# A change to a kernel

A Trainium2 kernel in raw Bass. Each change is traced through the code before it is run; then its result is given, and at the end why.

## The kernel

This version passes the check below. Parts that the changes do not touch are left out, as marked.

~~~python
from contextlib import ExitStack
import concourse.bass as bass
from concourse import mybir
F32 = mybir.dt.float32
F32R = mybir.dt.float32r
BF16 = mybir.dt.bfloat16
I16 = mybir.dt.int16
ALU = mybir.AluOpType
ACT = mybir.ActivationFunctionType
AX = mybir.AxisListType
P = 128
MAGIC = 12582912.0
QMAX = 127.0
CLIP = 1e-5
def decoder_layer(nc, x, ctx_in, w_qkva, gamma, Wq, Wkv, null_kv, Wout, ln_scale, ln_bias,
                  w_gate, w_up, w_down, out):
    B, N, D = x.shape
    MK, CTX = ctx_in.shape[1:]
    INNER = Wq.shape[1]
    DH = null_kv.shape[1]
    H = INNER // DH
    FI = w_gate.shape[0]
    T = B * N // P
    TB = N // P
    KD = D // P
    GT = 4
    GN = GT * P
    NG = T // GT
    HC = INNER // P
    J = MK + 1
    HB = H // 2
    CC = CTX // P
    FC = FI // P
    BM = B * MK
# ... lines 35 to 37 left out
    with ExitStack() as stack:
        def sbuf(name, shape, dt=F32):
            return stack.enter_context(nc.sbuf_tensor(name, shape, dt))
        def sem(name):
            return stack.enter_context(nc.semaphore(name))
        psum = stack.enter_context(nc.psum_tensor("psum", [P, 8, 512], F32))
        def bank(b, n=512):
            return psum[:, b, 0:n]
        def banks(b, n):
            return psum[:, b:b + n, :]
        xs = sbuf("xs", [P, T, D])
        VW = sbuf("VW", [P, B, HC, D])
        NR = P
# ... lines 51 to 93 left out
        with ExitStack() as early:
            region_w = early.enter_context(nc.sbuf_tensor("region_w", [P, KD * B * H * MK], F32))
            region_a = early.enter_context(nc.sbuf_tensor("region_a", [P, GT * D + 4 * KD * GN], F32))
            w1hi = early.enter_context(nc.sbuf_tensor("w1hi", [P, KD, 3 * D], F32R))
            w1lo = early.enter_context(nc.sbuf_tensor("w1lo", [P, KD, 3 * D], F32R))
            xT1hi = early.enter_context(nc.sbuf_tensor("xT1hi", [P, 2, KD, GN], F32R))
            xT1lo = early.enter_context(nc.sbuf_tensor("xT1lo", [P, 2, KD, GN], F32R))
            region_b = early.enter_context(nc.sbuf_tensor("region_b", [P, 2048 + 9216], F32))
# ... lines 102 to 107 left out
        def carve(region, spec):
            views, at = {}, 0
            for name, n in spec:
                views[name] = region[:, at:at + n]
                at += n
            assert at <= region.shape[1], (at, region.shape)
            return views
        GD = GT * D
# ... lines 116 to 129 left out
        wv = f["wv"].rearrange("p (k n) -> p k n", k=CC)
# ... lines 131 to 133 left out
        ctxThi = xT1hi_flat[:, 0:CC * BM].rearrange("p (k n) -> p k n", k=CC)
        kvwhi = xT1hi_flat[:, CC * BM:].rearrange("p (r k n) -> p r k n", r=2, k=CC)
        kvwlo = xT1lo_flat[:, 0:CC * BM].rearrange("p (r k n) -> p r k n", r=2, k=CC)
        ctxTlo = xT1lo_flat[:, CC * BM:].rearrange("p (k n) -> p k n", k=CC)
        kvT = f["kvT"].rearrange("p (r n) -> p r n", r=4)
        yTs = f["kvT"].rearrange("p (t d) -> p t d", t=GT)
        COPIED = 5
        WHOLE = 4
        def slot_of(h):
            return h - h % 4 + 2 * (h % 2) + (h % 4) // 2
        vw_flat = VW[:, :, :, :].rearrange("p b c n -> p (b c n)")
        wk = vw_flat[:, 0:CC * INNER].rearrange("p (k n) -> p k n", k=CC)
        wqT = vw_flat[:, CC * INNER:CC * INNER + HC * D].rearrange("p (c n) -> p c n", c=HC)
        xn1 = [a["xn"].rearrange("p (t d) -> p t d", t=GT),
               vw_flat[:, B * HC * D - GD:].rearrange("p (t d) -> p t d", t=GT)]
        WN = FI * D // P
# ... lines 150 to 175 left out
        wk_loaded = sem("wk_loaded")
        wv_loaded = sem("wv_loaded")
        null_loaded = sem("null_loaded")
        ln_loaded = sem("ln_loaded")
        FFN_LOADS = (16 * KD, 16 * KD, 16 * FC)
# ... lines 181 to 196 left out
        q_psum = sem("q_psum")
        sig_ready = sem("sig_ready")
        hid_done = sem("hid_done")
        y1_done = sem("y1_done")
        yT_psum = sem("yT_psum")
        yT_copied = sem("yT_copied")
        x1_done = sem("x1_done")
        st2_done = sem("st2_done")
        mv2_done = sem("mv2_done")
        ve2_done = sem("ve2_done")
        rstd2_done = sem("rstd2_done")
        nmr2_done = sem("nmr2_done")
        ctxT_psum = sem("ctxT_psum")
# ... lines 210 to 234 left out
        wscale_done = sem("wscale_done")
# ... lines 236 to 297 left out
        def positive(value):
            return not isinstance(value, int) or value > 0
        def registers(eng, *values):
            return [value if isinstance(value, int) else eng.to_reg(value) for value in values]
        def exists(n, count):
            return not isinstance(n, int) or 0 <= n < count
        def upto(n, count):
            return min(n, count) if isinstance(n, int) else n
        def filling(n):
            return isinstance(n, int) and 0 <= n < 5
        late_pairs = VW[:, :, HC // 2:, :].rearrange("p b c n -> p b (c n)")
        wsum = VW[:, B - 1, HC - 1, :]
        def e_of(t):
            return late_pairs[:, 2 * t:2 * t + 2, 0:HB * J] if t < 2 else \
                e2[:, t % 2, :].rearrange("p (r n) -> p r n", r=2)
        def p_of(t):
            return p2[:, 1 - t % 2, :]
        def score_bank(t):
            return 6 if t < 2 else 0
        def gate_bank(n):
            return 4 if n < T - 2 else 0
        def nh_of(t):
            return nh_end if t >= T - 6 and t % 2 == 0 else nh3
        def half(n):
            return n >> 1
        def batch(n):
            b = n >> (TB.bit_length() - 1)
            return b if isinstance(b, int) else b.with_bounds(min_val=0, max_val=B - 1)
        def groups(step):
            for g in range(-2, NG + 2):
                step(g, g % 2)
        def steps(step):
            for n in range(T):
                step(n, n % 4)
        block = stack.enter_context(nc.Block())
        @block.sync
        def _(sp):
            def load_by_columns(i, w):
                for k in range(w.shape[1] // P):
                    at = k * w.shape[0]
                    sp.dma_start(raw[i][:, at:at + w.shape[0]].rearrange("p (o c) -> p o c", c=P),
                                 w[:, k * P:(k + 1) * P].rearrange("(o p) c -> p o c", p=P)).then_inc(ffn_loaded[i], 16)
            def weight_T(i, wT):
                sp.wait_ge(tern_ready, i + 1)
                sp.dma_start_transpose(wT[:, :, :].rearrange("p k (o c) -> p (k o) c", c=P), tern[i]).then_inc(wT_ready[i], 16)
            sp.dma_start(xs[:, GT * 0:GT * 1, :], x_t[:, GT * 0:GT * 1, :]).then_inc(x_loaded[0], 16)
            sp.dma_start(w1, w_qkva.rearrange("(k p) n -> p k n", p=P)) \
                .then_inc(w1_loaded, 16)
            sp.dma_start(gcol[:, :], gamma.rearrange("(k p) -> p k", p=P),
                 allow_slow_non_contiguous=True) \
                .then_inc(gcol_loaded, 16)
            sp.dma_start(xs[:, GT * 1:GT * 2, :], x_t[:, GT * 1:GT * 2, :]).then_inc(x_loaded[1], 16)
            sp.dma_start(xs[:, GT * 2:GT * 3, :], x_t[:, GT * 2:GT * 3, :]).then_inc(x_loaded[2], 16)
            load_by_columns(0, w_gate)
            load_by_columns(1, w_up)
            sp.dma_start(xs[:, GT * 3:, :], x_t[:, GT * 3:, :]).then_inc(x_loaded[3], 16)
            load_by_columns(2, w_down)
            sp.dma_start(ctx_raw, ctx_in.rearrange("b m c -> (b m) c").rearrange("(r p) c -> p r c", p=P)) \
# ... lines 356 to 358 left out
            sp.dma_start(wk, Wkv[:, 0:INNER].rearrange("(k p) n -> p k n", p=P)) \
                .then_inc(wk_loaded, 16)
            for i in range(2):
                sp.dma_start(nulls[0:DH, i:i + 1], null_kv[i].rearrange("(d o) -> d o", o=1)) \
                    .then_inc(null_loaded, 16)
                sp.dma_start(nulls[DH:P, i:i + 1], null_kv[i].rearrange("(d o) -> d o", o=1)) \
                    .then_inc(null_loaded, 16)
            sp.dma_start(wv, Wkv[:, INNER:2 * INNER].rearrange("(k p) n -> p k n", p=P)) \
                .then_inc(wv_loaded, 16)
            sp.dma_start(wout, Wout.rearrange("(c p) n -> p c n", p=P)) \
                .then_inc(wout_loaded, 16)
            sp.dma_start(ls_bc[:, :], ln_scale.rearrange("(o d) -> o d", o=1).broadcast_to([P, D])) \
                .then_inc(ln_loaded, 16)
            sp.dma_start(lb_bc[:, :], ln_bias.rearrange("(o d) -> o d", o=1).broadcast_to([P, D])) \
                .then_inc(ln_loaded, 16)
            weight_T(0, wgT)
            weight_T(1, wuT)
            weight_T(2, wdT)
            def transpose_h(t):
                sp.wait_ge(nh_ready, t + 1)
                if t > 1:
                    sp.wait_ge(down_psum, t - 1)
                sp.dma_start_transpose(nhT3[t % 2], nh_of(t)).then_inc(nhT_ready[t % 2], 16)
            def transpose_z(t):
                sp.wait_ge(n3_ready, t + 1)
                if t > 1:
                    sp.wait_ge(up_psum, t - 1)
                sp.dma_start_transpose(nT3[:, t % 2, :, :], n3[:, t % 2, :]).then_inc(nT_ready[t % 2], 16)
            def store(t):
                sp.wait_ge(x3_done, t + 1)
                sp.dma_start(out_t[:, t, :], xs[:, t, :]).then_inc(stored, 16)
            def stages2_3(n, u4):
                if n == T - 1:
                    transpose_z(n - 3)
                if exists(n - 6, T):
                    transpose_h(n - 6)
                if n < T - 1 and exists(n - 3, T):
                    transpose_z(n - 3)
                if n < T - 1 and exists(n - 7, T):
                    store(n - 7)
# ... lines 399 to 414 left out
            store(T - 1)
            sp.wait_ge(stored, 16 * T)
        @block.gpsimd
        def _(pool):
# ... lines 419 to 430 left out
            def rounded(i):
                pool.wait_ge(wrecip_done, 1)
                pool.tensor_scalar(raw[i], raw[i], wrecip[:, (2, 3, 0)[i]:(2, 3, 0)[i] + 1], MAGIC, ALU.mult, ALU.add) \
                    .then_inc(magic_added, 1)
                pool.wait_ge(magic_added, i + 1)
                pool.tensor_scalar(raw[i], raw[i], 1.0, -MAGIC, ALU.mult, ALU.add).then_inc(round_done, 1)
            def split_context():
                pool.wait_ge(q_psum, NG)
                pool.wait_ge(ctxT_ready, 1)
                pool.tensor_copy(ctxThi, ctxT).then_inc(ctxT_hi_ready, 1)
                pool.wait_ge(ctxT_hi_ready, 1)
                pool.tensor_tensor(ctxTlo, ctxT, ctxThi.bitcast(F32), ALU.subtract).then_inc(ctxT_lo_ready, 1)
            def split_kvw(i):
                w = (wk if i < HC else wv)[:, :, (i % HC) * P:(i % HC + 1) * P]
                pool.wait_ge(wk_loaded if i < HC else wv_loaded, 16)
                if i > WHOLE + 1:
                    pool.wait_ge(fT_psum, i - 1)
                pool.tensor_copy(kvwhi[:, i % 2, :, :], w).then_inc(kvw_hi, 1)
                pool.wait_ge(kvw_hi, i - WHOLE + 1)
                pool.tensor_tensor(kvwlo[:, i % 2, :, :], w, kvwhi[:, i % 2, :, :].bitcast(F32), ALU.subtract) \
                    .then_inc(kvw_ready, 1)
            def stage1(g, u):
                if exists(g + 2, NG):
                    pool.wait_ge(pw_in_set, 2 * (g + 2) + 2)
                    pool.tensor_tensor(pw_out[:, :], pw_in[:, :], expo[:, :], ALU.pow).then_inc(pw_done, 1)
                if g == NG:
                    split_context()
                if exists(g - 2, NG):
                    pool.wait_ge(ve2_done, g - 1)
                    pool.tensor_tensor(rstd2[:, (g - 2) * GT:(g - 1) * GT], ve2[:, :], expo[:, 0:GT], ALU.pow) \
                        .then_inc(rstd2_done, 1)
                if exists(g - 1, COPIED):
                    pool.wait_ge(yT_copied, g)
                    rows = xs[:, (g - 1) * GT:g * GT, :]
                    pool.tensor_tensor(rows, rows, yTs, ALU.add).then_inc(x1_done, 1)
                if isinstance(g, int) and g == NG - 2:
                    pool.wait_ge(null_loaded, 64)
                    pool.tensor_scalar(nulls_neg[:, :], nulls[:, :], -1.0, 0.0, ALU.mult, ALU.add) \
                        .then_inc(nulls_negated, 1)
                    rounded(0)
                    rounded(1)
                if isinstance(g, int) and g == NG - 1:
                    rounded(2)
# ... lines 474 to 481 left out
            pool.wait_ge(wout_loaded, 16)
            pool.tensor_tensor(wsum, wout[:, 0, :], wout[:, 1, :], ALU.add).then_inc(wout_summed, 1)
            for pair in range(2, HC):
                pool.wait_ge(wout_summed, pair - 1)
                pool.tensor_tensor(wsum, wsum, wout[:, pair, :], ALU.add).then_inc(wout_summed, 1)
            split_kvw(HC + 5)
            def add_output(t):
                v = t % 2
                pool.wait_ge(y2_ready, t + 1)
                pool.tensor_tensor(y2[:, v, :], y2[:, v, :], ls_bc[:, :], ALU.mult).then_inc(y2_scaled, 1)
                pool.wait_ge(y2_scaled, t + 1)
                pool.tensor_tensor(y2[:, v, :], y2[:, v, :], lb_bc[:, :], ALU.add).then_inc(y2_biased, 1)
                pool.wait_ge(y2_biased, t + 1)
                pool.tensor_tensor(xs[:, t, :], xs[:, t, :], y2[:, v, :], ALU.add).then_inc(x2_done, 1)
            def probabilities(t):
                v = t % 2
# ... lines 498 to 500 left out
                if t < 2:
                    if t == 1:
                        pool.wait_ge(kvw_ready, 2 * HC - WHOLE)
                    for hh in range(2):
                        heads = slice(hh * HB, (hh + 1) * HB)
                        pool.tensor_tensor(p_of(t).rearrange("p (h j) -> p h j", j=MK)[:, heads, :],
                                           e_of(t)[:, hh, :].rearrange("p (h j) -> p h j", j=J)[:, :, 0:MK],
                                           rden[:, v, heads].unsqueeze(2).broadcast_to([P, HB, MK]), ALU.mult) \
                            .then_inc(*((p_ready, 1) if hh == 1 else (p_first, 1)))
                else:
                    e = e2[:, v, :].rearrange("p (h j) -> p h j", j=J)
# ... lines 512 to 514 left out
            def cast_h(t):
                pool.wait_ge(hq_done, t + 1)
                if t == T - 6:
                    pool.wait_ge(xT2_psum, T // 2)
                elif t > T - 6:
                    pool.wait_ge(nhT_ready[t % 2], 16 * (t // 2))
                elif t > 0:
                    pool.wait_ge(nhT_ready[(t - 1) % 2], 16 * ((t - 1) // 2 + 1))
                pool.tensor_copy(nh_of(t), nq3).then_inc(nh_ready, 1)
            def deviation4(t):
                u = t % 2
                pool.wait_ge(mv4_done, t + 1)
                if t > 1:
                    pool.wait_ge(z_ready, t - 1)
                pool.tensor_scalar(sc4[:, u, 0:1], mv4[:, u, 1:2], 1e-5, None, ALU.add).then_inc(ve4_done, 1)
                pool.wait_ge(ve4_done, t + 1)
                pool.tensor_tensor(sc4[:, u, 1:2], sc4[:, u, 0:1], expo[:, 0:1], ALU.pow).then_inc(rstd4_done, 1)
                pool.wait_ge(rstd4_done, t + 1)
                pool.tensor_scalar(sc4[:, u, 2:3], mv4[:, u, 0:1], sc4[:, u, 1:2], -1.0, ALU.mult, ALU.mult) \
                    .then_inc(nmr4_done, 1)
            def deviation3(t):
                u = t % 2
                pool.wait_ge(mv3_done, t + 1)
                pool.tensor_scalar(sc3[:, u, 0:1], mv3[:, u, 1:2], 1e-6, None, ALU.add).then_inc(ve3_done, 1)
                pool.wait_ge(ve3_done, t + 1)
                pool.tensor_tensor(sc3[:, u, 1:2], sc3[:, u, 0:1], expo[:, 0:1], ALU.pow).then_inc(rstd3_done, 1)
                pool.wait_ge(rstd3_done, t + 1)
                pool.tensor_scalar(sc3[:, u, 2:3], mv3[:, u, 0:1], sc3[:, u, 1:2], -1.0, ALU.mult, ALU.mult) \
                    .then_inc(nmr3_done, 1)
            def quantise_z(t):
                v = t % 2
                pool.wait_ge(qr_done, t + 1)
                pool.tensor_scalar(z3[:, v, :], z3[:, v, :], qr[:, v, 1:2], MAGIC, ALU.mult, ALU.add) \
                    .then_inc(zq_done, 1)
                pool.wait_ge(zq_done, t + 1)
                if t > 1:
                    pool.wait_ge(nT_ready[v], 16 * (t // 2))
                pool.tensor_scalar(n3[:, v, :], z3[:, v, :], 1.0, -MAGIC, ALU.mult, ALU.add).then_inc(n3_ready, 1)
            def stages2_3(n, u4):
                if exists(n - 1, T):
# ... lines 555 to 586 left out
        @block.scalar
        def _(act):
            act.preload_act_table(ACT.Sigmoid)
            def absum_of(i):
                act.wait_ge(ffn_loaded[i], FFN_LOADS[i])
                act.activation(tern[i], raw[i], ACT.Abs, accum_out=absum[:, i:i + 1]).then_inc(absum_done, 1)
            def stage1(g, u):
                v = 1 - u
                if exists(g - 1, COPIED):
                    act.wait_ge(yT_psum, g)
                    if positive(g - 1):
                        act.wait_ge(x1_done, g - 1)
                    act.activation(yTs, banks(6, 2).rearrange("p b (t d) -> p (b t) d", d=D), ACT.Copy) \
                        .then_inc(yT_copied, 1)
                if exists(g, NG):
                    act.wait_ge(a_psum, g + 1)
                    if positive(2 * g):
                        act.wait_ge(hid_done, 2 * g)
                    if positive(g - 1):
                        act.wait_ge(y1_done, g - 1)
                    act.activation(hid[:, u, :, :], banks(2, 2), ACT.Sigmoid).then_inc(sig_ready, 1)
                if exists(g + 1, NG):
                    act.wait_ge(xT1_psum, g + 2)
                    if positive(g):
                        act.wait_ge(q_psum, g)
                    act.activation(xT1hi[:, v, :, :], banks(0, 2), ACT.Copy).then_inc(xT1_hi, 1)
                if exists(g + 2, NG):
                    act.wait_ge(nmr1_done, g + 3)
                    if positive(g + 1):
                        act.wait_ge(xT1_psum, g + 1)
                    for t in range(GT):
                        act.activation(xn1[u][:, t, :], xs[:, (g + 2) * GT + t, :], ACT.Identity,
                                       bias=nmr1[:, u, t:t + 1], scale=r1[:, u, t:t + 1]).then_inc(xn1_done, 1)
                if g in (1, 2, 3):
                    absum_of(g - 1)
                if isinstance(g, int) and g == NG - 1:
                    act.wait_ge(ctxT_psum, 1)
                    act.activation(ctxT.rearrange("p k n -> p (k n)"), banks(0, 2).rearrange("p b n -> p (b n)"),
                                   ACT.Copy).then_inc(ctxT_ready, 1)
            act.wait_ge(w1_loaded, 16)
            act.wait_ge(gcol_loaded, 16)
            for k in range(KD):
                act.activation(w1hi[:, k, :], w1[:, k, :], ACT.Copy, scale=gcol[:, k:k + 1]).then_inc(w1_hi, 1)
            groups(stage1)
            act.preload_act_table(ACT.Exp)
# ... lines 632 to 635 left out
            def put_kvT(i):
                act.wait_ge(fT_psum, i + 1)
                if positive(i - 3):
                    act.wait_ge(fold_psum, i - 3 if i - 4 < HC else HC + (i - 4 - HC) // 2 + 1)
                null = 0 if i < HC else 1
                act.activation(kvT[:, i % 4, :], bank(i % 2, BM), ACT.Identity, bias=nulls_neg[:, null:null + 1]) \
                    .then_inc(kvT_ready, 1)
            def put_keys_hi(i):
                if i == 0:
                    act.wait_ge(wT_ready[0], 16)
                    act.wait_ge(wT_ready[1], 16)
                act.wait_ge(fold_psum, i + 1)
                for half_ in range(2):
                    at = slot_of(2 * i + half_) * MK
                    act.activation(Mhi[:, :, :, at:at + MK],
                                   bank(2 + 2 * (i % 2) + half_).rearrange("p (k b j) -> p k b j", k=KD, b=B),
                                   ACT.Copy).then_inc(m_hi, 1)
            def put_values_second(q):
                if q == 0:
                    act.wait_ge(wT_ready[2], 16)
                if q == 2:
                    act.wait_ge(p_ready, 2)
                act.wait_ge(fold_psum, HC + q + 1)
                for half_ in range(2):
                    act.activation(VW[:, 2:4, 2 * q + half_, :], bank(3 + 2 * half_).rearrange("p (b n) -> p b n", b=2),
                                   ACT.Copy).then_inc(vw_second, 1)
            def norm2(n, slot):
                act.activation(xn2[:, slot, :], xs[:, n, :], ACT.Identity, bias=nmr2[:, bass.ds(n, 1)],
                               scale=rstd2[:, bass.ds(n, 1)]).then_inc(xn2_ready, 1)
            def norm2_pair(q, r):
                if positive(q - 1):
                    act.wait_ge(xT2_psum, q - 1)
                norm2(2 * q, 2 * r)
                norm2(2 * q + 1, 2 * r + 1)
            def xT2_pair(q, r):
                act.wait_ge(xT2_psum, q + 1)
                if positive(4 * q - 4):
                    act.wait_ge(sim_psum, 4 * q - 4)
                act.activation(xT2hi[:, r, :, :], bank(6).rearrange("p (k n) -> p k n", k=KD), ACT.Copy) \
                    .then_inc(xT2_ready, 1)
            def norm_out(n, v):
                act.wait_ge(nmr3_done, n)
                if positive(n - 2):
                    act.wait_ge(x2_done, n - 2)
                act.activation(y2[:, v, :], bank(7, D), ACT.Identity, bias=sc3[:, v, 2:3],
                               scale=sc3[:, v, 1:2]).then_inc(y2_ready, 1)
            def silu_gate(n, v):
                if n < T - 2:
                    act.preload_act_table(ACT.Silu)
                act.wait_ge(gate_psum, n - 4)
                act.wait_ge(zw_done, n - 4)
                if positive(n - 6):
                    act.wait_ge(hq_done, n - 6)
                act.activation(hid3[v], banks(gate_bank(n), 2).rearrange("p b n -> p (b n)"), ACT.Silu,
                               scale=hzw[:, (n - 5) % 4, 2:3]).then_inc(silu_ready, 1)
            def quantise_h(t):
                if t < T - 6:
                    act.wait_ge(qr_done, t + 3)
                else:
                    act.wait_ge(qrh_done, t - (T - 6) + 1)
                if t > 0:
                    act.wait_ge(nh_ready, t)
                act.wait_ge(h_ready, t + 1)
                act.activation(nq3, hid3[t % 2], ACT.Copy, scale=qr[:, t % 2, 0:1]).then_inc(hq_done, 1)
            def norm3(n, v):
                act.wait_ge(nmr4_done, n - 2)
                if positive(n - 4):
                    act.wait_ge(n3_ready, n - 4)
                act.activation(z3[:, v, :], xs[:, n - 3, :], ACT.Identity, bias=sc4[:, v, 2:3],
                               scale=sc4[:, v, 1:2]).then_inc(z_ready, 1)
            act.wait_ge(nulls_negated, 1)
            put_kvT(0)
            for i in range(HC):
                put_kvT(i + 1)
                if i == HC - 1:
                    xT2_pair(0, 0)
                put_keys_hi(i)
                if i == 5:
                    act.wait_ge(nmr2_done, NG)
                    norm2_pair(0, 0)
            def exponential(t):
                act.wait_ge(shift_done, t + 1)
                act.wait_ge(sim_sub, 2 * t + 2)
                e = e_of(t) if t < 2 else e2[:, t % 2, :]
                act.activation(e, e, ACT.Exp, scale=-1.0).then_inc(exp_done, 1)
# ... lines 721 to 734 left out
            act.wait_ge(vnull_psum, 1)
            act.activation(vnull[:, :], psum[0:NR, 7, 0:D], ACT.Copy).then_inc(vnull_hi, 1)
            norm2(4, 0)
            put_values_second(3)
# ... lines 739 to 786 left out
            act.activation(nhT3[(T - 1) % 2][:, 0:FC // 2, :].rearrange("p k n -> p (k n)"),
                           bank(4).bitcast(BF16)[:, 0:FI // 2], ACT.Copy).then_inc(last_T, 1)
        @block.vector
        def _(dve):
            def ternary(i):
                dve.wait_ge(round_done, i + 1)
                dve.tensor_scalar(tern[i], raw[i], 1.0, -1.0, ALU.min, ALU.max).then_inc(tern_ready, 1)
            def stats2(g):
                dve.wait_ge(x1_done, g + 1)
                for t in range(GT):
                    dve.bn_stats(st2[:, t, :], xs[:, g * GT + t, :]).then_inc(st2_done, 1)
                for t in range(GT):
                    dve.wait_ge(st2_done, GT * g + t + 1)
                    dve.bn_aggr(mv2[:, t, :], st2[:, t, :]).then_inc(mv2_done, 1)
                dve.wait_ge(mv2_done, GT * (g + 1))
                dve.tensor_scalar(ve2[:, :], mv2[:, :, 1], 1e-5, None, ALU.add).then_inc(ve2_done, 1)
            def shift2(g):
                dve.wait_ge(rstd2_done, g + 1)
                dve.scalar_tensor_tensor(out=nmr2[:, g * GT:(g + 1) * GT], in0=mv2[:, :, 0], scalar=-1.0,
                                         in1=rstd2[:, g * GT:(g + 1) * GT], op0=ALU.mult, op1=ALU.mult) \
                    .then_inc(nmr2_done, 1)
            def xT1_lesser(g, slot):
                dve.wait_ge(xT1_hi, g + 1)
                dve.tensor_tensor(xT1lo[:, slot, :, :], banks(0, 2), xT1hi[:, slot, :, :].bitcast(F32),
                                  ALU.subtract).then_inc(xT1_ready, 1)
            def stage1(g, u):
                v = 1 - u
                if exists(g + 2, NG):
                    dve.wait_ge(x_loaded[min(g + 2, 3) if isinstance(g, int) else 3], 16)
                    for t in range(GT):
                        dve.bn_stats(st1[:, t, :], xs[:, (g + 2) * GT + t, :]).then_inc(st1_done, 1)
                    for t in range(GT):
                        count, = registers(dve, GT * (g + 2) + t + 1)
# ... lines 820 to 822 left out
                    dve.wait_ge(mv1_done, GT * (g + 3))
                    dve.tensor_scalar(pw_in[:, 0:GT], mv1[:, :, 1], 1e-5, None, ALU.add).then_inc(pw_in_set, 1)
                    dve.tensor_scalar(pw_in[:, GT:2 * GT], mv1[:, :, 1], 0.0, None, ALU.max) \
                        .then_inc(pw_in_set, 1)
                if isinstance(g, int) and g == -1:
                    xT1_lesser(g + 1, v)
                if exists(g - 2, NG):
                    stats2(g - 2)
                if exists(g - 1, NG) and g - 1 >= COPIED:
                    rows = xs[:, (g - 1) * GT:g * GT, :]
                    dve.wait_ge(yT_psum, g)
                    dve.tensor_tensor(rows, rows, banks(6, 2).rearrange("p b (t d) -> p (b t) d", d=D), ALU.add) \
                        .then_inc(x1_done, 1)
                if exists(g + 2, NG):
                    dve.wait_ge(pw_done, g + 3)
                    dve.scalar_tensor_tensor(out=nrm[:, 0, :], in0=pw_out[:, 0:GT], scalar=D ** 0.5,
                                             in1=pw_out[:, GT:2 * GT], op0=ALU.mult, op1=ALU.mult) \
                        .then_inc(nrm_done, 1)
                    dve.wait_ge(nrm_done, 3 * (g + 2) + 1)
# ... lines 842 to 863 left out
                if exists(g, NG):
# ... lines 865 to 868 left out
                    for k in range(KD):
                        dve.tensor_tensor_scan(out=hid[:, u, k, :], data0=hid[:, u, k, :], data1=bank(4 + k),
                                               initial=hid[:, v, k, GN - 1:GN] if u == 1 else 0.0,
                                               op0=ALU.mult, op1=ALU.add).then_inc(hid_done, 1)
                if exists(g + 1, NG) and not (isinstance(g, int) and g == -1):
                    xT1_lesser(g + 1, v)
                if exists(g, NG):
                    dve.wait_ge(q_psum, g + 1)
                    dve.wait_ge(hid_done, 2 * g + 2)
                    if positive(g - 1):
                        dve.wait_ge(yT_psum, g - 1)
                    dve.tensor_tensor(y1[:, u, :, :], banks(2, 2), hid[:, u, :, :], ALU.mult) \
                        .then_inc(y1_done, 1)
                if isinstance(g, int) and g == NG - 1:
                    ternary(1)
                if isinstance(g, int) and g == NG:
                    dve.wait_ge(wqT_psum, 2)
                    dve.tensor_scalar(wqT[:, HC // 2:HC, :].rearrange("p c n -> p (c n)"),
# ... lines 887 to 890 left out
                if g == 5:
                    dve.wait_ge(tot_psum, 1)
                    dve.tensor_scalar(wscale[:, 2:4], bank(6, 2), 1.0 / (FI * D), CLIP, ALU.mult, ALU.max) \
                        .then_inc(wscale_done, 1)
                    dve.tensor_scalar(wscale[:, 0:2], psum[:, 6, 2:3].broadcast_to([P, 2]), 1.0 / (FI * D), CLIP,
                                      ALU.mult, ALU.max).then_inc(wscale_done, 1)
                    dve.wait_ge(wscale_done, 2)
                    dve.reciprocal(wrecip[:, :], wscale[:, :]).then_inc(wrecip_done, 1)
            groups(stage1)
            def put_keys_lo(i):
                for half_ in range(2):
                    at = slot_of(2 * i + half_) * MK
                    dve.wait_ge(m_hi, 2 * i + half_ + 1)
                    dve.tensor_tensor(Mlo[:, :, :, at:at + MK],
                                      bank(2 + 2 * (i % 2) + half_).rearrange("p (k b j) -> p k b j", k=KD, b=B),
                                      Mhi[:, :, :, at:at + MK].bitcast(F32), ALU.subtract).then_inc(m_lo, 1)
            def put_values_first(q):
                if q == 0:
                    dve.wait_ge(wT_ready[2], 16)
                if q == 2:
                    dve.wait_ge(p_ready, 1)
                dve.wait_ge(fold_psum, HC + q + 1)
                for half_ in range(2):
                    dve.tensor_copy(VW[:, 0:2, 2 * q + half_, :], bank(2 + 2 * half_).rearrange("p (b n) -> p b n", b=2)) \
                        .then_inc(vw_first, 1)
            def xT2_lesser(q, r):
                dve.wait_ge(xT2_ready, q + 1)
                dve.tensor_tensor(xT2lo[:, r, :, :], bank(6).rearrange("p (k n) -> p k n", k=KD), xT2hi[:, r, :, :].bitcast(F32),
                                  ALU.subtract).then_inc(xT2_lo_ready, 1)
# ... lines 920 to 939 left out
            def exp_sum(n, slot):
                dve.wait_ge(exp_done, n + 1)
                if n < 2:
                    dve.tensor_reduce(den[:, :].rearrange("p (r h) -> p r h", r=2),
                                      e_of(n).rearrange("p r (h j) -> p r h j", j=J), AX.X, ALU.add).then_inc(den_done, 1)
                else:
                    dve.tensor_reduce(den[:, :], e2[:, slot, :].rearrange("p (h j) -> p h j", j=J), AX.X, ALU.add) \
                        .then_inc(den_done, 1)
            def exp_sum_reciprocal(n, slot):
                dve.wait_ge(den_done, n + 1)
                dve.reciprocal(rden[:, slot, :], den[:, :]).then_inc(rden_done, 1)
# ... lines 951 to 966 left out
            def hidden_layer(n, v):
                dve.wait_ge(up_psum, n - 4)
                dve.wait_ge(zw_done, n - 4)
                dve.wait_ge(silu_ready, n - 4)
                dve.scalar_tensor_tensor(out=hid3[v], in0=banks(2, 2).rearrange("p b n -> p (b n)"),
                                         scalar=hzw[:, (n - 5) % 4, 3:4], in1=hid3[v], op0=ALU.mult, op1=ALU.mult) \
                    .then_inc(h_ready, 1)
            def hidden_max(n, v):
                dve.wait_ge(h_ready, n - 4)
                dve.tensor_reduce(amax[:, v, 0:1], hid3[v], AX.X, ALU.max, apply_absolute_value=True) \
                    .then_inc(hmax_done, 1)
            def hidden_weight(t, v):
                dve.tensor_scalar(hzw[:, (t + 2) % 4, 0:1], qs[:, v, 0:1], wscale[:, 0:1], None, ALU.mult) \
                    .then_inc(hw_done, 1)
            def stats4(t):
                dve.wait_ge(x2_done, t + 1)
                if t > 1:
                    dve.wait_ge(nmr4_done, t - 1)
                dve.bn_stats(st4[:, t % 2, :], xs[:, t, :]).then_inc(st4_done, 1)
            def mean4(t):
                dve.wait_ge(st4_done, t + 1)
                dve.bn_aggr(mv4[:, t % 2, :], st4[:, t % 2, :]).then_inc(mv4_done, 1)
            def z_max(t):
                dve.wait_ge(z_ready, t + 1)
                dve.tensor_reduce(amax[:, t % 2, 1:2], z3[:, t % 2, :], AX.X, ALU.max, apply_absolute_value=True) \
                    .then_inc(zmax_done, 1)
# ... lines 993 to 1009 left out
            def scale_h(t):
                v = t % 2
                dve.wait_ge(hmax_done, t + 1)
                dve.tensor_scalar(qs[:, v, 0:1], amax[:, v, 0:1], CLIP, 1.0 / QMAX, ALU.max, ALU.mult) \
                    .then_inc(qsh_done, 1)
                dve.wait_ge(qsh_done, t - (T - 6) + 1)
                dve.reciprocal(qr[:, v, 0:1], qs[:, v, 0:1]).then_inc(qrh_done, 1)
                hidden_weight(t, v)
            def residual(n):
                if n < T - 6:
                    dve.wait_ge(zw_done, n + 3)
                else:
                    dve.wait_ge(hw_done, n - (T - 6) + 1)
                dve.wait_ge(down_psum, n + 1)
                dve.scalar_tensor_tensor(out=xs[:, n, :], in0=bank(5, D), scalar=hzw[:, (n + 2) % 4, 0:1],
                                         in1=xs[:, n, :], op0=ALU.mult, op1=ALU.add) \
                    .then_inc(x3_done, 1)
# ... lines 1027 to 1067 left out
            def last_values(t):
                hidden_layer(t + 5, t % 2)
            def last_max(t):
                hidden_max(t + 5, t % 2)
# ... lines 1072 to 1103 left out
            dve.wait_ge(qrh_done, 6)
            dve.tensor_scalar(row, row, qr[:, (T - 1) % 2, 0:1], MAGIC, ALU.mult, ALU.add).then_inc(last_scaled, 1)
            dve.wait_ge(last_scaled, 1)
            dve.wait_ge(nhT_ready[(T - 1) % 2], 16 * ((T - 1) // 2))
            dve.tensor_scalar(nh_of(T - 1), row, 1.0, -MAGIC, ALU.mult, ALU.add).then_inc(last_quantised, 1)
            residual(T - 3)
            dve.wait_ge(last_psum, 2)
# ... lines 1111 to 1116 left out
        def _(pe):
            def group(dst, terms):
                for i, (lhsT, rhs) in enumerate(terms):
                    mm = pe.matmul(dst, lhsT, rhs, start=i == 0, stop=i == len(terms) - 1)
                return mm
            pe.wait_ge(ident_set, 4)
            pe.wait_ge(consts_set, 4)
            def kv_T(i):
                if positive(i - 1):
                    pe.wait_ge(kvT_ready, i - 1)
                if i < WHOLE:
                    pe.wait_ge(ctxT_ready, 1)
                    pe.wait_ge(wk_loaded, 16)
                    group(bank(i % 2, BM), [(wk[:, k, i * P:(i + 1) * P], ctxT[:, k, :]) for k in range(CC)]) \
                        .then_inc(fT_psum, 1)
                    return
                pe.wait_ge(ctxT_lo_ready, 1)
                pe.wait_ge(kvw_hi, i - WHOLE + 1)
                for j, (w, c_) in enumerate(((kvwhi, ctxThi), (kvwhi, ctxTlo), (kvwlo, ctxThi))):
                    if j == 2:
                        pe.wait_ge(kvw_ready, i - WHOLE + 1)
                    for k in range(CC):
                        mm = pe.matmul(bank(i % 2, BM), w[:, i % 2, k, :], c_[:, k, :], start=j == 0 and k == 0,
                                       stop=j == 2 and k == CC - 1)
                mm.then_inc(fT_psum, 1)
            def stage1(g, u):
                v = 1 - u
                def project(part, k, b):
                    at = part * D + k * P
                    terms = [(w[:, kk, at:at + P], xT[:, u, kk, :])
                             for w, xT in ((w1hi, xT1hi), (w1lo, xT1hi), (w1hi, xT1lo)) for kk in range(KD)]
                    for i, (lhsT, rhs) in enumerate(terms):
                        if i == 2 * KD:
                            pe.wait_ge(xT1_ready, g + 1)
                        mm = pe.matmul(bank(b), lhsT, rhs, start=i == 0, stop=i == len(terms) - 1)
                    return mm
                if exists(g, NG):
                    pe.wait_ge(w1_split, KD)
                    pe.wait_ge(xT1_hi, g + 1)
                    if positive(2 * g):
                        pe.wait_ge(hid_done, 2 * g)
                    project(1, 0, 4)
                if g == NG:
                    kv_T(0)
                if exists(g - 1, NG):
                    pe.wait_ge(y1_done, g)
                    if positive(g - 1):
                        pe.wait_ge(yT_copied if g - 2 < COPIED else x1_done, g - 1)
                    if g == 6:
                        pe.wait_ge(wscale_done, 2)
                    for t in range(GT):
                        for k in range(KD):
                            at = (t % 2) * D + k * P
                            mm = pe.transpose(psum[:, 6 + t // 2, at:at + P], y1[:, v, k, t * P:(t + 1) * P],
                                              ident[:, :])
                    mm.then_inc(yT_psum, 1)
                if exists(g, NG):
                    if positive(g):
                        pe.wait_ge(y1_done, g)
                    project(2, 0, 2)
                    project(2, 1, 3).then_inc(a_psum, 1)
# ... lines 1178 to 1195 left out
                if exists(g, NG):
                    pe.wait_ge(sig_ready, g + 1)
                    project(0, 0, 2)
                    project(0, 1, 3).then_inc(q_psum, 1)
                if g == 5:
                    pe.wait_ge(absum_done, 3)
                    pe.wait_ge(yT_copied, 5)
                    group(bank(6, 3), [(ones[:, :], absum[:, :])]).then_inc(tot_psum, 1)
            groups(stage1)
            def wq_T(part):
                for c_ in range(part * HC // 2, (part + 1) * HC // 2):
                    for k in range(KD):
                        mm = pe.transpose(psum[:, 2 + c_ // 2, (c_ % 2) * D + k * P:(c_ % 2) * D + (k + 1) * P],
                                          wq_raw[:, k, c_ * P:(c_ + 1) * P], ident[:, :])
                mm.then_inc(wqT_psum, 1)
            def fold_keys(i):
                pe.wait_ge(wqT0_ready, 1)
                pe.wait_ge(wqT1_ready, 1)
                pe.wait_ge(kvT_ready, i + 1)
                if positive(i - 1):
                    pe.wait_ge(m_lo, 2 * (i - 1))
                first = 2 + 2 * (i % 2)
                for k in range(KD):
                    for half_ in range(2):
                        rows = slice(half_ * DH, (half_ + 1) * DH)
                        mm = pe.matmul(psum[:, first + half_, k * BM:(k + 1) * BM], wqT[rows, i, k * P:(k + 1) * P],
                                       kvT[rows, i % 4, :], start=True, stop=True)
                mm.then_inc(fold_psum, 1)
# ... lines 1224 to 1241 left out
            def null_values():
                pe.wait_ge(nv_set, 2)
                pe.wait_ge(wout_summed, HC - 1)
                pe.matmul(psum[0:NR, 7, 0:D], nvsel[:, :], wsum, start=True, stop=True).then_inc(vnull_psum, 1)
            def pair_T(q, r):
                pe.wait_ge(xn2_ready, 2 * q + 2)
                if positive(q):
                    pe.wait_ge(xT2_lo_ready, q)
                for k in range(KD):
                    for t in range(2):
                        mm = pe.transpose(psum[:, 6, k * 2 * P + t * P:k * 2 * P + (t + 1) * P],
                                          xn2[:, 2 * r + t, k * P:(k + 1) * P], ident[:, :])
                mm.then_inc(xT2_psum, 1)
            pe.wait_ge(wq_loaded, 16)
            pe.wait_ge(y1_done, NG)
            wq_T(0)
            pe.wait_ge(hid_done, 2 * NG)
            wq_T(1)
            kv_T(1)
            for i in range(HC):
                kv_T(i + 2)
                fold_keys(i)
                if i == HC - 2:
                    pe.wait_ge(x1_done, NG)
                    pair_T(0, 0)
            def scores_half(n, hh, u4, q, b):
                pe.wait_ge(xT2_lo_ready, q + 1)
                if positive(2 * n - 1 + hh):
                    pe.wait_ge(sim_sub, 2 * n - 1 + hh)
                group(bank(score_bank(n) + hh), [(xT[:, (u4 // 2) % 2, k, (u4 % 2) * P:(u4 % 2 + 1) * P],
                                  m[:, k, b, hh * HB * MK:(hh + 1) * HB * MK])
                                 for k in range(KD) for xT, m in ((xT2hi, Mhi), (xT2hi, Mlo), (xT2lo, Mhi))]) \
                    .then_inc(sim_psum, 1)
# ... lines 1275 to 1294 left out
            def down(t, n):
                pe.wait_ge(nhT_ready[t % 2], 16 * (t // 2 + 1))
                pe.wait_ge(pT1_ready, upto(n + 1, T))
                if positive(n - 4):
                    pe.wait_ge(silu_ready, min(n - 4, T - 7))
                if t > 0:
                    pe.wait_ge(x3_done, t)
                group(bank(5, D), [(nhT3[t % 2][:, k, :], wdT[:, k, :]) for k in range(FC)]).then_inc(down_psum, 1)
            def gate_up(n, slot, down_between=None):
                pe.wait_ge(nT_ready[slot], 16 * ((n - 5) // 2 + 1))
                def up():
                    if positive(n - 5):
                        pe.wait_ge(h_ready, n - 5)
                    for j in range(2):
                        mm = group(bank(2 + j), [(nT3[:, slot, k, :], wuT[:, k, j * 512:(j + 1) * 512]) for k in range(KD)])
                    mm.then_inc(up_psum, 1)
# ... lines 1311 to 1398 left out
_INS = ['x', 'ctx_2048', 'L0_attn_w_qkva', 'L0_attn_gamma', 'L0_xattn_Wq', 'L0_xattn_Wkv', 'L0_xattn_null_kv',
        'L0_xattn_Wout', 'L0_xattn_ln_scale', 'L0_xattn_ln_bias', 'L0_ffn_w_gate', 'L0_ffn_w_up', 'L0_ffn_w_down']
def kernel(**inputs):
# ... lines 1402 to 1407 left out
    for name in _INS:
        a = _np.ascontiguousarray(inputs[name])
        arrays[f"in_{name}_dram"] = a
        args.append(nc.dram_tensor(f"in_{name}_dram", a.shape, _mybir.dt.from_np(a.dtype), kind="ExternalInput").ap())
    shape = arrays["in_x_dram"].shape
    args.append(nc.dram_tensor("out_dram", shape, _mybir.dt.float32, kind="ExternalOutput").ap())
# ... lines 1414 to 1417 left out
~~~

## The check

Each version is built for the chip and then run in the instruction-level simulator with its race detector on. The run must end, and the outputs must be finite and agree with the reference within bounds. A version can fail by a data race, a semaphore race, a deadlock, NaN or inf, wrong values, a read of memory that it has not written, or a refusal by the build. The simulator fills memory that was never written with NaN and refuses most reads of bytes that still belong to an earlier tile. The race detector takes semaphore waits and drains, with what follows from them, as order. Queue order serves between TensorE's matmuls and transposes, except in the row-tile case below; on another engine it does not order a compute instruction's write after an earlier compute instruction's read, whatever the distance. It also counts as data races, when nothing orders them, two engines on one PSUM bank and 32-partition quadrant, reads included; two matmuls from different row tiles of one tiling mode into one bank and quadrant; and two Pool instructions in which different Q7 cores both read or both write the same 16 partitions, the cores being counted from each operand's start partition. A wait on an engine's compute instruction covers its earlier compute instructions. Most reads of SBUF or PSUM bytes last written under another tensor's name are refused, padding included.

## Change 1, to the kernel above

~~~diff
--- before.py
+++ after.py
@@ -137,7 +137,11 @@
         ctxTlo = xT1lo_flat[:, CC * BM:].rearrange("p (k n) -> p k n", k=CC)
         kvT = f["kvT"].rearrange("p (r n) -> p r n", r=4)
         yTs = f["kvT"].rearrange("p (t d) -> p t d", t=GT)
+        y_planes = f["wv"][:, 0:KD * GN].bitcast(I16).rearrange("p (s n) -> p s n", s=2)
+        y_planes_T = f["wv"][:, KD * GN:2 * KD * GN].bitcast(I16).rearrange("p (s j d) -> p s j d", s=2, d=P)
+        yTs_planes = f["wv"][:, 2 * KD * GN:3 * KD * GN]
         COPIED = 5
+        WHOLE_Y = 4
         WHOLE = 4
         def slot_of(h):
             return h - h % 4 + 2 * (h % 2) + (h % 4) // 2
@@ -200,6 +204,9 @@
         y1_done = sem("y1_done")
         yT_psum = sem("yT_psum")
         yT_copied = sem("yT_copied")
+        y_split = sem("y_split")
+        y_plane_T = sem("y_plane_T")
+        y_merged = sem("y_merged")
         x1_done = sem("x1_done")
         st2_done = sem("st2_done")
         mv2_done = sem("mv2_done")
@@ -318,6 +325,12 @@
             return 4 if n < T - 2 else 0
         def nh_of(t):
             return nh_end if t >= T - 6 and t % 2 == 0 else nh3
+        def y_plane(u, plane):
+            return a["y"][:, u * KD * GN:(u + 1) * KD * GN].bitcast(I16).rearrange("p (n s) -> p n s", s=2)[:, :, plane]
+        def merged_plane(plane):
+            return yTs_planes.bitcast(I16).rearrange("p (t k d s) -> p k t d s", t=GT, k=KD, s=2)[:, :, :, :, plane]
+        def turned_plane(plane):
+            return y_planes_T[:, plane, :, :].rearrange("p (k t) d -> p k t d", k=KD)
         def half(n):
             return n >> 1
         def batch(n):
@@ -363,17 +376,29 @@
                     .then_inc(null_loaded, 16)
                 sp.dma_start(nulls[DH:P, i:i + 1], null_kv[i].rearrange("(d o) -> d o", o=1)) \
                     .then_inc(null_loaded, 16)
-            sp.dma_start(wv, Wkv[:, INNER:2 * INNER].rearrange("(k p) n -> p k n", p=P)) \
-                .then_inc(wv_loaded, 16)
+            wv_rows = Wkv[:, INNER:2 * INNER].rearrange("(k p) n -> p k n", p=P)
+            sp.dma_start(wv[:, CC - 1:, :], wv_rows[:, CC - 1:, :]).then_inc(wv_loaded, 16)
             sp.dma_start(wout, Wout.rearrange("(c p) n -> p c n", p=P)) \
                 .then_inc(wout_loaded, 16)
             sp.dma_start(ls_bc[:, :], ln_scale.rearrange("(o d) -> o d", o=1).broadcast_to([P, D])) \
                 .then_inc(ln_loaded, 16)
             sp.dma_start(lb_bc[:, :], ln_bias.rearrange("(o d) -> o d", o=1).broadcast_to([P, D])) \
                 .then_inc(ln_loaded, 16)
+            def transpose_y(g):
+                for plane in range(2):
+                    sp.wait_ge(y_split, 2 * (g - WHOLE_Y) + plane + 1)
+                    if g > WHOLE_Y:
+                        sp.wait_ge(y_merged, 2 * (g - WHOLE_Y))
+                    sp.dma_start_transpose(y_planes_T[:, plane, :, :], y_planes[:, plane, :]) \
+                        .then_inc(y_plane_T, 16)
+            for g in range(WHOLE_Y, NG - 1):
+                transpose_y(g)
             weight_T(0, wgT)
             weight_T(1, wuT)
+            transpose_y(NG - 1)
             weight_T(2, wdT)
+            sp.wait_ge(x1_done, NG)
+            sp.dma_start(wv[:, 0:CC - 1, :], wv_rows[:, 0:CC - 1, :]).then_inc(wv_loaded, 16)
             def transpose_h(t):
                 sp.wait_ge(nh_ready, t + 1)
                 if t > 1:
@@ -442,7 +467,7 @@
                 pool.tensor_tensor(ctxTlo, ctxT, ctxThi.bitcast(F32), ALU.subtract).then_inc(ctxT_lo_ready, 1)
             def split_kvw(i):
                 w = (wk if i < HC else wv)[:, :, (i % HC) * P:(i % HC + 1) * P]
-                pool.wait_ge(wk_loaded if i < HC else wv_loaded, 16)
+                pool.wait_ge(wk_loaded if i < HC else wv_loaded, 16 if i < HC else 32)
                 if i > WHOLE + 1:
                     pool.wait_ge(fT_psum, i - 1)
                 pool.tensor_copy(kvwhi[:, i % 2, :, :], w).then_inc(kvw_hi, 1)
@@ -459,10 +484,17 @@
                     pool.wait_ge(ve2_done, g - 1)
                     pool.tensor_tensor(rstd2[:, (g - 2) * GT:(g - 1) * GT], ve2[:, :], expo[:, 0:GT], ALU.pow) \
                         .then_inc(rstd2_done, 1)
-                if exists(g - 1, COPIED):
+                if exists(g - 1, WHOLE_Y):
                     pool.wait_ge(yT_copied, g)
                     rows = xs[:, (g - 1) * GT:g * GT, :]
                     pool.tensor_tensor(rows, rows, yTs, ALU.add).then_inc(x1_done, 1)
+                elif exists(g - 1, COPIED):
+                    for plane in range(2):
+                        pool.wait_ge(y_plane_T, 16 * (plane + 1))
+                        pool.tensor_copy(merged_plane(plane), turned_plane(plane)).then_inc(y_merged, 1)
+                    pool.wait_ge(y_merged, 2)
+                    rows = xs[:, (g - 1) * GT:g * GT, :]
+                    pool.tensor_tensor(rows, rows, yTs_planes.rearrange("p (t d) -> p t d", t=GT), ALU.add).then_inc(x1_done, 1)
                 if isinstance(g, int) and g == NG - 2:
                     pool.wait_ge(null_loaded, 64)
                     pool.tensor_scalar(nulls_neg[:, :], nulls[:, :], -1.0, 0.0, ALU.mult, ALU.add) \
@@ -590,9 +622,21 @@
             def absum_of(i):
                 act.wait_ge(ffn_loaded[i], FFN_LOADS[i])
                 act.activation(tern[i], raw[i], ACT.Abs, accum_out=absum[:, i:i + 1]).then_inc(absum_done, 1)
+            def merge_y(g):
+                for plane in range(2):
+                    act.wait_ge(y_plane_T, 32 * (g - WHOLE_Y) + 16 * (plane + 1))
+                    if plane == 0:
+                        act.wait_ge(x1_done, g)
+                    act.activation(merged_plane(plane), turned_plane(plane), ACT.Copy).then_inc(y_merged, 1)
             def stage1(g, u):
                 v = 1 - u
-                if exists(g - 1, COPIED):
+                if exists(g - 1, NG) and g - 1 >= WHOLE_Y:
+                    act.wait_ge(y1_done, g)
+                    for plane in range(2):
+                        if g - 1 > WHOLE_Y:
+                            act.wait_ge(y_plane_T, 32 * (g - 1 - WHOLE_Y) - 16 * (1 - plane))
+                        act.activation(y_planes[:, plane, :], y_plane(v, plane), ACT.Copy).then_inc(y_split, 1)
+                if exists(g - 1, WHOLE_Y):
                     act.wait_ge(yT_psum, g)
                     if positive(g - 1):
                         act.wait_ge(x1_done, g - 1)
@@ -619,6 +663,8 @@
                                        bias=nmr1[:, u, t:t + 1], scale=r1[:, u, t:t + 1]).then_inc(xn1_done, 1)
                 if g in (1, 2, 3):
                     absum_of(g - 1)
+                if g in (COPIED + 1, COPIED + 2):
+                    merge_y(g - 1)
                 if isinstance(g, int) and g == NG - 1:
                     act.wait_ge(ctxT_psum, 1)
                     act.activation(ctxT.rearrange("p k n -> p (k n)"), banks(0, 2).rearrange("p b n -> p (b n)"),
@@ -709,6 +755,8 @@
                 put_kvT(i + 1)
                 if i == HC - 1:
                     xT2_pair(0, 0)
+                if i == 0:
+                    merge_y(NG - 1)
                 put_keys_hi(i)
                 if i == 5:
                     act.wait_ge(nmr2_done, NG)
@@ -826,13 +874,13 @@
                         .then_inc(pw_in_set, 1)
                 if isinstance(g, int) and g == -1:
                     xT1_lesser(g + 1, v)
+                if exists(g - 2, NG) and g - 2 >= COPIED:
+                    rows = xs[:, (g - 2) * GT:(g - 1) * GT, :]
+                    dve.wait_ge(y_merged, 2 * (g - 1 - WHOLE_Y))
+                    dve.tensor_tensor(rows, rows, yTs_planes.rearrange("p (t d) -> p t d", t=GT), ALU.add) \
+                        .then_inc(x1_done, 1)
                 if exists(g - 2, NG):
                     stats2(g - 2)
-                if exists(g - 1, NG) and g - 1 >= COPIED:
-                    rows = xs[:, (g - 1) * GT:g * GT, :]
-                    dve.wait_ge(yT_psum, g)
-                    dve.tensor_tensor(rows, rows, banks(6, 2).rearrange("p b (t d) -> p (b t) d", d=D), ALU.add) \
-                        .then_inc(x1_done, 1)
                 if exists(g + 2, NG):
                     dve.wait_ge(pw_done, g + 3)
                     dve.scalar_tensor_tensor(out=nrm[:, 0, :], in0=pw_out[:, 0:GT], scalar=D ** 0.5,
@@ -875,8 +923,10 @@
                 if exists(g, NG):
                     dve.wait_ge(q_psum, g + 1)
                     dve.wait_ge(hid_done, 2 * g + 2)
-                    if positive(g - 1):
+                    if positive(g - 1) and g - 2 < WHOLE_Y:
                         dve.wait_ge(yT_psum, g - 1)
+                    elif positive(g - 1):
+                        dve.wait_ge(y_split, 2 * (g - 1 - WHOLE_Y))
                     dve.tensor_tensor(y1[:, u, :, :], banks(2, 2), hid[:, u, :, :], ALU.mult) \
                         .then_inc(y1_done, 1)
                 if isinstance(g, int) and g == NG - 1:
@@ -1158,12 +1208,10 @@
                     project(1, 0, 4)
                 if g == NG:
                     kv_T(0)
-                if exists(g - 1, NG):
+                if exists(g - 1, WHOLE_Y):
                     pe.wait_ge(y1_done, g)
                     if positive(g - 1):
-                        pe.wait_ge(yT_copied if g - 2 < COPIED else x1_done, g - 1)
-                    if g == 6:
-                        pe.wait_ge(wscale_done, 2)
+                        pe.wait_ge(yT_copied, g - 1)
                     for t in range(GT):
                         for k in range(KD):
                             at = (t % 2) * D + k * P
@@ -1199,7 +1247,7 @@
                     project(0, 1, 3).then_inc(q_psum, 1)
                 if g == 5:
                     pe.wait_ge(absum_done, 3)
-                    pe.wait_ge(yT_copied, 5)
+                    pe.wait_ge(yT_copied, WHOLE_Y)
                     group(bank(6, 3), [(ones[:, :], absum[:, :])]).then_inc(tot_psum, 1)
             groups(stage1)
             def wq_T(part):
@@ -1262,7 +1310,7 @@
                 kv_T(i + 2)
                 fold_keys(i)
                 if i == HC - 2:
-                    pe.wait_ge(x1_done, NG)
+                    pe.wait_ge(wscale_done, 2)
                     pair_T(0, 0)
             def scores_half(n, hh, u4, q, b):
                 pe.wait_ge(xT2_lo_ready, q + 1)
~~~

### Trace

1. The hunks, in the diff's order:
 - New views over `f["wv"]`: `y_planes`, `y_planes_T` (int16) and `yTs_planes` (fp32). New constant `WHOLE_Y = 4`.
 - New semaphores `y_split`, `y_plane_T`, `y_merged`.
 - Helper views `y_plane`, `merged_plane`, `turned_plane`.
 - SP: the `wv` load is cut in two; `transpose_y` DMAs go around the `weight_T` ones.
 - Pool: `split_kvw` waits for 32 on `wv_loaded`; group 4 is merged and added from planes.
 - ACT: plane splits in stage1, `merge_y` for groups 5, 6 and 7.
 - DVE: the adds of groups 5 and up come from `yTs_planes`; the `y1` reuse wait becomes `y_split`.
 - PE: y transposes only for groups 0 to 3, `yT_copied` 4 before the totals, and `wscale_done` before `pair_T`.

2. Shapes. `banks(6, 2)` viewed with GT=4 rows over two 512-wide banks gives D=256, KD=2, GN=512. The loop's `merge_y(g - 1)` at g=6, 7 plus `merge_y(NG - 1)` must cover groups 5, 6 and 7, so NG=8. `xT1hi_flat` holds 2·2·512=2048 columns, which `CC * BM` plus `2·CC·128` must fit. CC=4 and BM=256 fill it, and HC=8 then fits the other views (`VW` is 8192 for B=4). On that reading `wv` is 4096 words. The three views take words 0–1023, 1024–2047 and 2048–3071; the early load takes `wv[:, 3:]`, words 3072–4095. The four are disjoint.

3. Is the data path right? `y_plane` takes one 16-bit half of each word of `a["y"]`, 1024 per partition. ACT copies int16 through fp32, exact for 16 bits. The transpose turns eight 128-column blocks into `(j d)`, j = k·4+t. `turned_plane` splits j as `(k t)`, and `merged_plane` writes `t k d s`, so each half returns to its own half-word. The destination is SBUF, the dtype is two bytes wide, and SP is an HWDGE issuer, which is legal. All transposes stay on SP, so no second transposing stream arises.

4. Does ACT overwrite `y_planes` too early? For g−1=5, plane 0 waits for `y_plane_T` 16 and plane 1 for 32; for group 6, 48 and 64; for group 7, 80 and 96. Intended meaning: 16 is "plane 0 of group 4 landed". The Pool side reads the same numbers, `pool.wait_ge(y_plane_T, 16 * (plane + 1))`, and `merge_y` waits for 48, 64 and so on.

5. Can those intermediate values be met by the wrong DMA? In `transpose_y(4)` SP waits for `y_split` 1, issues plane 0, waits for `y_split` 2, and issues plane 1. Nothing there waits for plane 0 to land. `y_split` 2 comes from ACT's second copy at stage 5, where `g - 1 > WHOLE_Y` is false, so ACT does not wait for the DMA either. Both transposes can be in flight and both `.then_inc(y_plane_T, 16)`. The Trainium skill, under DMA, says that each engine posts its own +1, that completion is not FIFO per issuing engine, and that two DMAs in flight on one semaphore can satisfy a wait before the earlier one has landed.

6. Does another line put the two planes in order? The only extra wait, `sp.wait_ge(y_merged, 2 * (g - WHOLE_Y))`, stands under `g > WHOLE_Y` and has the same value for both planes, so it orders group against group only. For group 5, y_split 4 needs ACT's plane 1 copy, which waits for `y_plane_T` 32: that covers group 4's planes, not group 5's plane 0. The waits for 16, 48 and 80 therefore stay ambiguous. The existing code gives its in-flight transposes separate counters, `nhT_ready[t % 2]`, `nT_ready[...]` and `wT_ready[i]`. A wait for 16 that either plane's increments can meet is a semaphore race; Pool's read of `turned_plane(0)` is also unproven behind it. Waits for full totals (32, 64) are sound.

7. Remaining counters. `wv_loaded` collects two DMAs but is read only at 32, their total, in the printed lines. `y_merged` is raised by Pool for group 4, then by ACT; `merge_y(5)` waits for `x1_done` 5, which Pool raises after its add, itself behind `pool.wait_ge(y_merged, 2)`. `x1_done` passes from Pool to DVE through `y_merged` 4.

8. Buffers. `y1` slot 0 at g=6 waits for `y_split` 2, covering group 4; at g=5 it waits for `yT_psum` 4, covering group 3. `yTs_planes` is rewritten only after `x1_done` g. The late `wv` load waits for `x1_done` 8, behind the last read of the planes. PSUM bank 6: totals follow `yT_copied` 4, and `pair_T` follows `wscale_done` 2, after both DVE reads.

9. Deadlock? ACT stage 6 ends in `merge_y(5)`, needing `y_plane_T` 64; SP's group 5 transposes need `y_split` 4 (ACT stage 6 start) and `y_merged` 2 (Pool stage 5). Group 7's transposes sit behind `weight_T(1)`, needing `ternary(1)` at DVE stage 7. DVE stage 9 waits for `y_merged` 8, from ACT after `put_kvT(1)`, whose `kv_T(1)` waits on nothing DVE does in stage 9. No cycle shows; `ternary(0)`'s call, `ternary(2)`'s call and part of Pool's tail are left out.

10. Weighing. Layout, bank 6 and buffer reuse hold in the printed lines. The fault is the shared `y_plane_T` read at odd multiples of 16 while two transposes are in flight, first met with group 4. The related data race on the planes is its consequence, so the forecast is that the check stops on the semaphore.

Verdict before the run: it fails with a semaphore race (chance of passing: 10 in 100).

### Result

The version failed with a semaphore race.

~~~text
SemaphoreRace: Pool (I-411) waits for semaphore $140 y_plane_T >= 16, which can be met by SP (I-82) (incremented it to 16) and also by SP (I-84) (incremented it to 32): on hardware the wait may pass after either.
~~~

## Trying a fix

Steps 5 and 6 found it: the SP transposes I-82 and I-84 both raise `y_plane_T`, so Pool's I-411 wait for 16 is ambiguous. Each plane needs its own counter; that also mends both ACT waits and keeps the two transposes independent.

~~~diff
--- before.py
+++ after.py
@@ -206,5 +206,5 @@
         yT_copied = sem("yT_copied")
         y_split = sem("y_split")
-        y_plane_T = sem("y_plane_T")
+        y_plane_T = [sem(f"y_plane_T{plane}") for plane in range(2)]
         y_merged = sem("y_merged")
         x1_done = sem("x1_done")
@@ -391,5 +391,5 @@
                         sp.wait_ge(y_merged, 2 * (g - WHOLE_Y))
                     sp.dma_start_transpose(y_planes_T[:, plane, :, :], y_planes[:, plane, :]) \
-                        .then_inc(y_plane_T, 16)
+                        .then_inc(y_plane_T[plane], 16)
             for g in range(WHOLE_Y, NG - 1):
                 transpose_y(g)
@@ -491,5 +491,5 @@
                 elif exists(g - 1, COPIED):
                     for plane in range(2):
-                        pool.wait_ge(y_plane_T, 16 * (plane + 1))
+                        pool.wait_ge(y_plane_T[plane], 16)
                         pool.tensor_copy(merged_plane(plane), turned_plane(plane)).then_inc(y_merged, 1)
                     pool.wait_ge(y_merged, 2)
@@ -625,5 +625,5 @@
             def merge_y(g):
                 for plane in range(2):
-                    act.wait_ge(y_plane_T, 32 * (g - WHOLE_Y) + 16 * (plane + 1))
+                    act.wait_ge(y_plane_T[plane], 16 * (g - WHOLE_Y + 1))
                     if plane == 0:
                         act.wait_ge(x1_done, g)
@@ -635,5 +635,5 @@
                     for plane in range(2):
                         if g - 1 > WHOLE_Y:
-                            act.wait_ge(y_plane_T, 32 * (g - 1 - WHOLE_Y) - 16 * (1 - plane))
+                            act.wait_ge(y_plane_T[plane], 16 * (g - 1 - WHOLE_Y))
                         act.activation(y_planes[:, plane, :], y_plane(v, plane), ACT.Copy).then_inc(y_split, 1)
                 if exists(g - 1, WHOLE_Y):
~~~

Each plane's counter rises once per group. The next transpose of that plane waits for `y_merged` and `y_split`, which follow the earlier waits by Pool and ACT, so no later increment can meet them. Counts per plane are 16, 32, 48 and 64. One more semaphore is used. The remaining risk is a second fault hidden so far: a left-out user of `y1` or of the `wv` space, or a wait in left-out lines. The printed order looks complete. Chance of passing: 72 in 100.

The patched version passed the check.

The run confirms that one counter per plane removes the race and that no hidden fault stops the check; no chip run of the patched version is shown. It cures the fault: the waits now name the plane, no order is added, and both transposes of a group may still be in flight. It costs one more semaphore and gives up no part of the change. The two ACT waits were mended alongside Pool's, and no run tested them alone.

## Why change 1 failed

A wait for one DMA's share of a semaphore names that DMA only if no other in flight together with it can raise it. The rule comes from the message and from the Trainium skill on DMA, which reports stale reads on trn2. Before the change, group 4's `yTs` came from an ACT copy out of PSUM behind `yT_copied`, with no DMA between. A chip could merge stale bytes from `turned_plane(0)`; no chip run of this kernel is shown.

The trace in hindsight. The cause was reached correctly. Step 5 decided it, by asking whether anything waits for plane 0 before plane 1 is issued; step 6 showed that `y_merged` separates groups, not planes. Step 6 lists 16, 48 and 80; `merge_y(NG - 1)` also waits for 96 + 16 = 112, which belongs in that list. Step 2 infers HC=8 and NG=8 from views and calls, since the shapes are not printed. Step 9 leaves some calls to left-out lines. The patched version settles the doubts of steps 7 to 9 for the simulator, since it keeps those counters, buffers and waits, apart from the split of `y_plane_T`.

To carry over. When a change issues two DMAs on one semaphore and waits for the first one's share alone, check that the second is issued only after the first has landed; otherwise the wait does not identify which data arrived.
